# A change to a kernel

A Trainium2 kernel in raw Bass. Each change is traced through the code before it is run; then its result is given, and at the end why.

## The inputs

The reference program's inputs, by name, type and shape:

~~~text
x: float32 [32, 256, 256]
ctx_1024: float32 [32, 256, 256]
_lenS2: int32 [32]
mask_1x1xSxS2_ff0: float32 [1, 1, 256, 256]
g_xattn: float32 [2]
g_ffn: float32 [2]
L0_xattn_Wq: float32 [256, 256]
L0_xattn_Wk: float32 [256, 256]
L0_xattn_Wv: float32 [256, 256]
L0_xattn_Wd: float32 [256, 256]
L0_xattn_W1: float32 [256, 1024]
L0_xattn_b1: float32 [1024]
L0_xattn_W2: float32 [1024, 256]
L0_xattn_b2: float32 [256]
L0_xattn_g1: float32 [256]
L0_xattn_be1: float32 [256]
L0_xattn_g2: float32 [256]
L0_xattn_be2: float32 [256]
L0_ffn_clip_x: float32 [1]
L0_ffn_clip_down: float32 [1]
L0_ffn_w_gate: float32 [704, 256]
L0_ffn_w_up: float32 [704, 256]
L0_ffn_w_down: float32 [256, 704]
L1_xattn_Wq: float32 [256, 1024]
L1_xattn_Wk: float32 [256, 1024]
L1_xattn_Wv: float32 [256, 1024]
L1_xattn_Wo: float32 [1024, 256]
L1_ffn_w_gate: float32 [768, 256]
L1_ffn_w_up: float32 [768, 256]
L1_ffn_w_down: float32 [256, 768]
~~~

## The kernel

This version passes the check below. Parts that the changes do not touch are left out, as marked.

~~~python
import concourse.bass as bass
from concourse import mybir
from contextlib import ExitStack
F32 = mybir.dt.float32
F32R = mybir.dt.float32r
BF16 = mybir.dt.bfloat16
I8 = mybir.dt.int8
I16 = mybir.dt.int16
ALU = mybir.AluOpType
ACT = mybir.ActivationFunctionType
AX = mybir.AxisListType
P = 128
B, S, D = 32, 256, 256
TT = S // P
DT = D // P
H = 16
FF = 1024
FT = FF // P
EPS = 1e-5
LOWEST = -3.4028234e38
def raw(ap):
    return ap.bitcast(F32)
class Tiles:
# ... lines 24 to 30 left out
    def sem(self, name):
        self.sems.append(self.nc.alloc_semaphore(f"{self.prefix}_{name}"))
        return self.sems[-1]
    def loop_sem(self, name):
        self.primed.append(self.sem(name))
        return self.primed[-1]
# ... lines 37 to 46 left out
def matmul_split(nc, out, pairs, start=True, stop=True):
    n = len(pairs)
    for k, ((w_hi, w_lo), (x_hi, x_lo)) in enumerate(pairs):
        nc.tensor.matmul(out, w_lo, x_hi, start=start and k == 0, stop=False)
        nc.tensor.matmul(out, w_hi, x_lo, start=False, stop=False)
        last = nc.tensor.matmul(out, w_hi, x_hi, start=False, stop=stop and k == n - 1)
    return last
# ... lines 54 to 74 left out
class Body:
    def __init__(self, i, c, n=None):
        self.i, self.c, self.n = i, c, n
    def on(self, off):
        return self.n is None or 0 <= self.n + off < B
# ... lines 80 to 84 left out
    def at(self, off=0):
        return lambda per, k: self.value(2 * per, (self.c + off) * per + k + 1)
    def alternate(self, off):
        return lambda k: self.value(16, (self.c + off) // 2 * 16 + k + 1)
    def par(self, off=0):
        return (self.c + off) % 2
# ... lines 91 to 100 left out
def attention_layer(nc, prefix, x_in, ctx_in, x_out, xn_out, w, gate, absmax, ident, eps_tile, minus_half, dh, ffn):
# ... lines 102 to 104 left out
    VW = 32 if ffn else dh
    ZH = P // VW
    ZT = H // ZH
    VG = H * VW // 512
    STEPS = H // 2 * TT
    ZS = ZH // 2 * TT
    QS = STEPS // QT
    ZB = 2 if ffn else 4
    EB, PB, SB = 2, 4, 4
    SC = 2
    MB = 3
# ... lines 116 to 135 stand in the diff
        split = lambda name, shape: (t.sb(name + "_hi", shape, F32R), t.sb(name + "_lo", shape, F32R))
        wq, wk = split("wq", [P, DT, H * dh]), split("wk", [P, DT, H * dh])
        wv = split("wv", [P, DT, H * VW])
        wo = split("wo", [P, ZT, D])
        k_blocks = t.sb("k_blocks", [P, 2, QT, HPT, S], F32R)
        if ffn:
            w1, w2 = split("w1", [P, DT, FF]), split("w2", [P, FT, D])
            mask = t.sb("mask", [P, TT, S])
            b1 = t.sb("b1", [P, FT])
            rows = {n: t.sb(n, [P, D]) for n in ("b2", "g1", "be1", "g2", "be2")}
        with ExitStack() as inner:
            ti = Tiles(nc, inner, prefix + "w")
            names = ["Wq", "Wk", "Wv", "Wo"] + (["W1", "W2"] if ffn else [])
            shapes = {"Wq": [P, DT, H * dh], "Wk": [P, DT, H * dh], "Wv": [P, DT, H * dh], "Wo": [P, ZT, D],
                      "W1": [P, DT, FF], "W2": [P, FT, D]}
# ... lines 151 to 153 left out
            with nc.Block() as block:
                @block.sync
                def _(sp):
                    for n in ("Wq", "Wk", "Wv"):
                        sp.dma_start(stage[n][:], w[n].rearrange("(k p) n -> p k n", p=P)).then_inc(loaded[n], 16)
                    if ffn:
                        sp.wait_ge(zeroed, 1)
                        src = w["Wo"].rearrange("(g j d) n -> j d g n", j=ZH, d=dh)
                        for j in range(ZH):
                            sp.dma_start(stage["Wo"][VW * j:VW * j + dh, :, :], src[j]).then_inc(loaded["Wo"], 16)
# ... lines 164 to 166 left out
                        with nc.allow_non_contiguous_dma(reason="one load of 1024 elements"):
# ... lines 168 to 174 left out
                def _(dve):
                    if ffn:
                        nc.vector.memset(stage["Wo"][:], 0.0).then_inc(zeroed, 1)
                        nc.vector.memset(raw(wv[0][:]), 0.0).then_inc(zeroed, 1)
                        nc.vector.memset(raw(wv[1][:]), 0.0).then_inc(zeroed, 1)
                    nc.vector.memset(raw(k_blocks[:]), 0.0)
# ... lines 181 to 183 left out
                    for n, (name, dst) in enumerate([("Wq", wq), ("Wk", wk), ("Wv", wv), ("Wo", wo)] +
                                                    ([("W1", w1), ("W2", w2)] if ffn else [])):
                        src, hi, lo = stage[name][:], dst[0][:], dst[1][:]
                        if name == "Wv" and ffn:
                            dve.wait_ge(zeroed, 3)
                            src = src.rearrange("p k (h d) -> p (k h) d", d=dh)
                            hi, lo = (a.rearrange("p k (h v) -> p (k h) v", v=VW)[:, :, 0:dh] for a in (hi, lo))
                        dve.wait_ge(loaded[name], 16 * (ZH if name == "Wo" and ffn else 1))
                        nc.vector.tensor_copy(hi, src).then_inc(hi_ready, 1)
                        dve.wait_ge(hi_ready, n + 1)
                        nc.vector.tensor_tensor(lo, src, raw(hi), ALU.subtract)
        x, ctx, x_res = t.sb("x", [P, 2, TT, D]), t.sb("ctx", [P, 2, TT, D]), t.sb("x_res", [P, 2, TT, D])
        stats = t.sb("stats", [P, LNS, TT, 6])
        mean_var = t.sb("mean_var", [P, LNS, TT, 2])
        var_eps = t.sb("var_eps", [P, LNS, TT])
        rstd = t.sb("rstd", [P, LNS, TT])
        xn = t.sb("xn", [P, 2, TT, D])
        xT, cT = split("xT", [P, DT, S]), split("cT", [P, DT, S])
        QB = 2 if ffn else 1
        qT = split("qT", [P, QB, QT, S])
        kT = t.sb("kT", [P, 2, QT, S], F32R) if ffn else None
        v = t.sb("v", [P, 2, TT, H * VW])
        scores_masked = t.sb("scores_masked", [P, EB, 2, S]) if ffn else None
        row_max, minus_max = t.sb("row_max", [P, SB, 2]), t.sb("minus_max", [P, SB, 2])
        exps = t.sb("exps", [P, EB, 2, S])
        sums, inv_sums = t.sb("sums", [P, SB, 2]), t.sb("inv_sums", [P, SB, 2])
        probs = t.sb("probs", [P, PB, 2, S])
        pT = t.sb("pT", [P, ZB, TT, ZH, S])
        zT = split("zT", [P, ZT, S])
        x_new, xn_new = t.sb("x_new", [P, 2, TT, D]), t.sb("xn_new", [P, 2, TT, D])
        tile_max = t.sb("tile_max", [P, 1])
        if ffn:
            x5, x5_b2 = t.sb("x5", [P, TT, D]), t.sb("x5_b2", [P, TT, D])
            x5T = split("x5T", [P, DT, S])
            hid = t.sb("hid", [P, 2, 2, S])
            hT = split("hT", [P, FT, S])
            y = t.sb("y", [P, TT, D])
        ps_scores = [t.ps(f"ps_scores{i}", [P, 2, S]) for i in range(SC)]
        ps_pT = [t.ps(f"ps_pT{i}", [P, TT, 2, P]) for i in range(2)]
        ps_z = t.ps("ps_z", [P, 512])
        ps_misc = [t.ps(f"ps_misc{i}", [P, 512]) for i in range(MB)]
# ... lines 225 to 231 stand in the diff
        (xn_done, scores_full, scores_free, max_done, minus_max_done, exp_done, inv_done, probs_done, pT_full, pT_done,
         z_full, z_hi_done, z_done, x_new_done, xn_new_done, absmax_step, wait_carried, sp_wait_carried, xn_new_normal) = (t.loop_sem(x) for x in (
             "xn_done", "scores_full", "scores_free", "max_done", "minus_max_done", "exp_done", "inv_done", "probs_done",
             "pT_full", "pT_done", "z_full", "z_hi_done", "z_done", "x_new_done", "xn_new_done", "absmax_step",
             "wait_carried", "sp_wait_carried", "xn_new_normal"))
        if ffn:
            hT_done = [t.loop_sem(f"hT_done{g}") for g in range(FT // 2)]
            x5_normal, x5_step, x5_done, x5_b2_done, y_normal, y_step, y_done = (t.loop_sem(x) for x in (
                "x5_normal", "x5_step", "x5_done", "x5_b2_done", "y_normal", "y_step", "y_done"))
# ... lines 241 to 244 left out
        def step(body, r):
            return body.on(-1 if r < 0 else 0), r % STEPS
        def evacuate_pT(eng, copy, body, s):
# ... lines 248 to 251 left out
            eng.wait_ge(pT_full, body.at()(STEPS, s - 3 + 1))
            if r % ZS == 0:
                eng.wait_ge(z_full, body.at(-1 if s < 3 else 0)(ZT, z - ZB + 1))
            copy(pT[:, z % ZB, :, j:j + 2, qt * P:(qt + 1) * P], ps_pT[r % 2][:, :, :, :]).then_inc(pT_done, 1)
        with nc.Block() as block:
            @block.sync
            def _(sp):
                def fill_blocks(body, q):
                    if body.on(1):
                        sp.wait_ge(done["K0"], body.at(1)(1, 1))
                        sp.sem_inc(sp_wait_carried, 1)
                        sp.wait_ge(scores_full, body.at()(STEPS, QS * (q + 1) if body.on(0) else 0))
                        for h in range(HPT):
                            rows_h = slice(h * dh, (h + 1) * dh)
                            sp.dma_start(raw(k_blocks[rows_h, :, q, h, :]), raw(kT[rows_h, :, q, :])).then_inc(blocks_filled[q], 16)
                def body(b):
                    if b.on(2):
                        sp.wait_ge(full["CT"], b.at(0)(1, 1))
# ... lines 270 to 272 left out
                    if ffn:
                        fill_blocks(b, 0)
                    if b.on(LAST):
# ... lines 276 to 279 left out
                        sp.dma_start(xn_out_tiles[b.batch(LAST)], xn_new[:, par]).then_inc(xn_stored[par], 16)
                    if b.on(0):
                        sp.wait_ge(x_new_done, b.at(-2)(1, 1))
                        sp.dma_start(x_res[:, b.par()], x_tiles[b.batch(0)]).then_inc(res_loaded[b.par()], 16)
                    if ffn:
                        fill_blocks(b, 1)
                run_bodies(sp, body)
                for par in range(2):
                    sp.wait_ge(x_stored[par], 16 * (B // 2) + 1)
                    sp.wait_ge(xn_stored[par], 16 * (B // 2) + 1)
# ... lines 290 to 305 stand in the diff
                            last = nc.tensor.transpose(out[:, d * S + tt * P:d * S + (tt + 1) * P],
                                                       src[:, tt, d * P:(d + 1) * P], ident[:])
                    return last
                def project(out, wt, src, tile0):
                    for j in range(2):
                        c = slice((tile0 + j) * P, (tile0 + j + 1) * P)
                        last = matmul_split(nc, out[:, j * S:(j + 1) * S],
# ... lines 313 to 327 stand in the diff
                        last = transposes(out, ctx[:, par])
                    elif m == "XT":
                        pe.wait_ge(xn_done, at(TT, TT))
                        last = transposes(out, xn[:, par])
                    elif m == "X5":
                        pe.wait_ge(x5_done, at(1, 1))
                        last = transposes(out, x5)
                    elif m[0] == "Q":
                        pe.wait_ge(done["XT"], at(1, 1))
                        last = project(out, wq, xT, 2 * int(m[1]))
                    elif m[0] == "K":
                        pe.wait_ge(done["CT"], at(1, 1))
                        last = project(out, wk, cT, 2 * int(m[1]))
                    elif m[0] == "V":
                        pe.wait_ge(done["CT"], at(1, 1))
                        tt, g = int(m[1]) // VG, int(m[1]) % VG
                        c, n = slice(tt * P, (tt + 1) * P), slice(g * 512, (g + 1) * 512)
# ... lines 345 to 363 stand in the diff
                            g, qt = s // TT, s % TT
                            q_tile, h0 = 2 * g // HPT, 2 * g % HPT
                            if s % (2 * QS) == 0:
                                pe.wait_ge(done[f"Q{q_tile // 2}"], b.at()(1, 1))
                                if not ffn:
                                    pe.wait_ge(done[f"K{q_tile // 2}"], b.at()(1, 1))
                            if ffn and s % QS == 0:
                                pe.wait_ge(blocks_filled[q_tile], b.at()(16 * HPT, 16 * HPT))
                            pe.wait_ge(scores_free, b.at()(STEPS, s - SC + 1))
                            c = slice(qt * P, (qt + 1) * P)
                            qb = b.par() if ffn else 0
                            matmul_split(nc, ps_scores[s % SC][:, :, :],
                                         [((qT[0][:, qb, q_tile, c], qT[1][:, qb, q_tile, c]),
                                           [k_blocks[:, half, q_tile, h0:h0 + 2, :] for half in range(2)])]
                                         ).then_inc(scores_full, 1)
                        exists, r = step(b, s - 3)
                        if exists:
                            pe.wait_ge(probs_done, b.at()(STEPS, s - 3 + 1))
                            pe.wait_ge(pT_done, b.at()(STEPS, s - 3 - 1))
# ... lines 383 to 388 left out
                        if exists and r % ZS == ZS - 1:
                            z, off = r // ZS, -1 if s < 4 else 0
                            pe.wait_ge(pT_done, b.at()(STEPS, s - 4 + 1))
                            if z == 0:
                                for m in done:
                                    if m[0] == "V":
                                        pe.wait_ge(done[m], b.at(off)(1, 1))
                            pe.wait_ge(z_done, b.at(off)(ZT, z))
                            vp = v[:, b.par(off)]
                            for kt in range(TT):
                                for j in range(ZH):
                                    h = z * ZH + j
# ... lines 401 to 409 stand in the diff
                whole = bank[:, :].rearrange("p (j s) -> p j s", j=2)
                if m[0] == "Q":
                    return [(qT[half][:, b.par(off) if ffn else 0, 2 * int(m[1]):2 * int(m[1]) + 2, :], whole)]
                if m[0] == "K" and ffn:
                    return [(kT[:, half, :, :], whole)]
                if m[0] == "K":
                    return [(k_blocks[h * dh:(h + 1) * dh, half, 2 * int(m[1]):2 * int(m[1]) + 2, h, :],
                             whole[h * dh:(h + 1) * dh]) for h in range(HPT)]
                return [({"XT": xT, "CT": cT, "X5": x5T if ffn else None}[m][half][:, :, :], whole)]
            @block.scalar
            def _(act):
                def outlet(b, m, off):
                    at = b.at(off)
                    act.wait_ge(full[m], at(1, 1))
                    if m[0] == "H":
                        g = int(m[1])
                        act.wait_ge(hT_done[(g - 2) % 4], at(1, 1) if g >= 2 else at(1, 0))
                        for j in range(2):
                            ins = nc.scalar.activation(hid[:, g % 2, j, :], ps_misc[bank_of[m]][:, j * S:(j + 1) * S], ACT.Relu,
                                                       bias=b1[:, 2 * g + j:2 * g + j + 1], scale=1.0)
                        ins.then_inc(done[m], 1)
                        return
                    if m == "XT":
                        act.wait_ge(full[LAST_Q], at(1, 0))
                    elif m == "CT":
                        act.wait_ge(full[LAST_K], at(1, 0))
                        act.wait_ge(full[LAST_V], at(1, 0))
                    elif m == "X5":
                        act.wait_ge(full["H3"], at(1, 0))
                    elif m == "K0" and ffn:
                        for q in range(QT):
                            act.wait_ge(blocks_filled[q], at(16 * HPT, 0))
                    elif m[0] == "Q" and ffn:
                        act.wait_ge(scores_full, b.at(off - 1)(STEPS, 0))
                    else:
                        act.wait_ge(scores_full, b.at(off - 1)(STEPS, 2 * QS * (int(m[1]) + 1)))
                    for dst, bank in destination(b, m, off, 0):
                        ins = nc.scalar.copy(dst, bank)
                    ins.then_inc(hi[m], 1)
                def body(b):
                    for s in range(STEPS):
                        if ffn:
                            evacuate_pT(act, nc.scalar.copy, b, s)
                        exists, r = step(b, s - 5)
                        if exists and r % ZS == ZS - 1:
                            z, off = r // ZS, -1 if s < 5 else 0
                            act.wait_ge(z_full, b.at(off)(ZT, z + 1))
# ... lines 457 to 464 stand in the diff
                            act.wait_ge(minus_max_done, b.at()(STEPS, s + 1))
                            act.wait_ge(probs_done, b.at()(STEPS, s - EB + 1))
                            for h in range(2):
                                nc.scalar.activation(exps[:, s % EB, h, :], src[:, h, :], ACT.Exp,
                                                     bias=minus_max[:, s % SB, h:h + 1], scale=1.0,
                                                     accum_out=sums[:, s % SB, h:h + 1]).then_inc(exp_done, 1)
                            if not ffn:
                                act.wait_ge(exp_done, b.at()(2 * STEPS, 2 * s + 2))
                                act.sem_inc(scores_free, 1)
                run_bodies(act, body)
            @block.vector
            def _(dve):
                def carry_wait():
                    dve.sem_inc(wait_carried, 1)
                def statistics(b, off, n, src):
                    for tt in range(TT):
                        nc.vector.bn_stats(stats[:, n, tt, :], src[:, tt, :]).then_inc(stats_done[n], 1)
                    dve.wait_ge(stats_done[n], b.at(off)(TT, TT))
                    carry_wait()
                    for tt in range(TT):
                        nc.vector.bn_aggr(mean_var[:, n, tt, :], stats[:, n, tt, :]).then_inc(mean_var_done[n], 1)
                def normalize(b, off, n, dst, src, ready):
                    dve.wait_ge(rstd_done[n], b.at(off)(1, 1))
                    for tt in range(TT):
                        nc.vector.tensor_scalar(dst[:, tt, :], src[:, tt, :], mean_var[:, n, tt, 0:1],
                                                rstd[:, n, tt:tt + 1], ALU.subtract, ALU.mult).then_inc(ready, 1)
                    dve.wait_ge(ready, b.at(off)(TT, TT))
                def outlet(b, m, off):
                    at = b.at(off)
                    if m[0] == "H":
                        g = int(m[1])
                        dve.wait_ge(done[m], at(1, 1))
                        dve.wait_ge(full["Y"], at(1, 0))
                        nc.vector.tensor_copy(hT[0][:, 2 * g:2 * g + 2, :], hid[:, g % 2]).then_inc(hi[m], 1)
                        dve.wait_ge(hi[m], at(1, 1))
                        nc.vector.tensor_tensor(hT[1][:, 2 * g:2 * g + 2, :], hid[:, g % 2], raw(hT[0][:, 2 * g:2 * g + 2, :]),
                                                ALU.subtract).then_inc(hT_done[g], 1)
                    elif m[0] == "V":
                        tt, g = int(m[1]) // VG, int(m[1]) % VG
                        dve.wait_ge(full[m], at(1, 1))
                        dve.wait_ge(z_full, b.at(off - 1)(ZT, 0))
                        nc.vector.tensor_copy(v[:, b.par(off), tt, g * 512:(g + 1) * 512],
                                              ps_misc[bank_of[m]][:, :]).then_inc(done[m], 1)
                    else:
                        dve.wait_ge(hi[m], at(1, 1))
                        for (dst, bank), (high, _) in zip(destination(b, m, off, 1), destination(b, m, off, 0)):
                            ins = nc.vector.tensor_tensor(dst, bank, raw(high), ALU.subtract)
                        ins.then_inc(done[m], 1)
                def background(b, s):
                    if s == LN_Y[0] and b.on(-2):
                        dve.wait_ge(full["Y"], b.at(-2)(1, 1))
                        dve.wait_ge(x5_b2_done, b.at(-2)(1, 1))
                        nc.vector.tensor_tensor(flat(y[:]), ps_misc[bank_of["Y"]][:, :], flat(x5_b2[:]), ALU.add).then_inc(done["Y"], 1)
                        dve.wait_ge(done["Y"], b.at(-2)(1, 1))
                        statistics(b, -2, 2, y)
                    if s == LN_Y[1] and b.on(-2):
                        normalize(b, -2, 2, y, y, y_normal)
                    if s == LN_O[0] and b.on(-1):
                        dve.wait_ge(full["O"], b.at(-1)(1, 1))
                        statistics(b, -1, 1, ps_misc[bank_of["O"]][:, :].rearrange("p (t d) -> p t d", d=D))
                    if s == LN_O[1] and b.on(-1):
                        dve.wait_ge(full["X5"], b.at(-1)(1, 0))
                        dve.wait_ge(x5_b2_done, b.at(-1)(1, 0))
                        normalize(b, -1, 1, x5, ps_misc[bank_of["O"]][:, :].rearrange("p (t d) -> p t d", d=D), x5_normal)
                        dve.sem_inc(done["O"], 1)
                    if s == LN_X[0] and b.on(1):
                        dve.wait_ge(x_loaded[b.par(1)], b.alternate(1)(16))
                        statistics(b, 1, 0, x[:, b.par(1)])
                    if s == LN_X[1] and b.on(1):
                        dve.wait_ge(full["XT"], b.at(0)(1, 0))
                        if ffn:
                            dve.wait_ge(x5_done, b.at(0)(1, 0))
                        normalize(b, 1, 0, xn[:, b.par(1)], x[:, b.par(1)], xn_done)
                    if s == LN_OUT[0] and b.on(LAST):
# ... lines 539 to 541 left out
                        if ffn:
                            dve.wait_ge(y_done, at(1, 1))
                            src = flat(y[:])
                        else:
                            dve.wait_ge(full["O"], at(1, 1))
                            src = ps_misc[bank_of["O"]][:, :]
                        nc.vector.scalar_tensor_tensor(flat(x_new[:, par]), src, gate, flat(x_res[:, par]),
                                                       ALU.mult, ALU.add).then_inc(x_new_done, 1)
                        dve.wait_ge(x_new_done, at(1, 1))
                        if not ffn:
                            dve.sem_inc(done["O"], 1)
                        statistics(b, LAST, LNS - 1, x_new[:, par])
                    if s == LN_OUT[1] and b.on(LAST):
# ... lines 555 to 563 left out
                def body(b):
                    for s in range(STEPS):
                        if b.on(0):
                            qt, e, r = s % TT, s % EB, s % SB
                            dve.wait_ge(scores_full, b.at()(STEPS, s + 1))
                            dve.wait_ge(exp_done, b.at()(2 * STEPS, 2 * (s - EB + 1)))
                            if ffn:
# ... lines 571 to 576 left out
                                dve.wait_ge(max_done, b.at()(2 * STEPS, 2 * s + 2))
# ... lines 578 to 581 left out
                                nc.vector.tensor_reduce(minus_max[:, r, :], ps_scores[s % SC][:, :, :], axis=AX.X,
                                                        op=ALU.max, negate=True).then_inc(minus_max_done, 1)
                        exists, r = step(b, s - 1)
                        if exists:
                            dve.wait_ge(exp_done, b.at()(2 * STEPS, 2 * (s - 1) + 2))
                            dve.wait_ge(probs_done, b.at()(STEPS, s - 1 - SB + 1))
                            nc.vector.reciprocal(inv_sums[:, r % SB, :], sums[:, r % SB, :]).then_inc(inv_done, 1)
                        if not ffn:
                            evacuate_pT(dve, nc.vector.tensor_copy, b, s)
                        exists, r = step(b, s - 5)
                        if exists and r % ZS == ZS - 1:
                            z, off = r // ZS, -1 if s < 5 else 0
# ... lines 594 to 601 stand in the diff
            @block.gpsimd
            def _(pool):
                def inverse_deviation(b, off, n):
                    pool.wait_ge(mean_var_done[n], b.at(off)(TT, TT))
                    nc.gpsimd.tensor_tensor(var_eps[:, n, :], mean_var[:, n, :, 1], eps_tile[:], ALU.add).then_inc(var_eps_done[n], 1)
                    pool.wait_ge(var_eps_done[n], b.at(off)(1, 1))
                    nc.gpsimd.tensor_tensor(rstd[:, n, :], var_eps[:, n, :], minus_half[:], ALU.pow).then_inc(rstd_done[n], 1)
                def body(b):
                    row = lambda n: rows[n][:].unsqueeze(1).broadcast_to([P, TT, D])
                    for s in range(STEPS):
                        exists, r = step(b, s - 1)
                        if exists:
                            pool.wait_ge(inv_done, b.at()(STEPS, s - 1 + 1))
                            pool.wait_ge(pT_full, b.at()(STEPS, s - 1 - PB + 1))
                            nc.gpsimd.tensor_tensor(probs[:, r % PB], exps[:, r % EB],
                                                    inv_sums[:, r % SB, :].unsqueeze(2).broadcast_to([P, 2, S]),
                                                    ALU.mult).then_inc(probs_done, 1)
                        for n, off, slots in ((0, 1, LN_X), (1, -1, LN_O), (2, -2, LN_Y), (LNS - 1, LAST, LN_OUT)):
                            if s == slots[0] and b.on(off):
                                inverse_deviation(b, off, n)
                        if s == LN_O[1] and b.on(-1):
                            at = b.at(-1)
                            pool.wait_ge(x5_normal, at(TT, TT))
                            nc.gpsimd.tensor_tensor(x5[:], x5[:], row("g1"), ALU.mult).then_inc(x5_step, 1)
                            pool.wait_ge(x5_step, at(2, 1))
# ... lines 627 to 632 stand in the diff
                        if s == LN_Y[1] and b.on(-2):
                            at = b.at(-2)
                            pool.wait_ge(y_normal, at(TT, TT))
                            nc.gpsimd.tensor_tensor(y[:], y[:], row("g2"), ALU.mult).then_inc(y_step, 1)
                            pool.wait_ge(y_step, at(1, 1))
                            nc.gpsimd.tensor_tensor(y[:], y[:], row("be2"), ALU.add).then_inc(y_done, 1)
                run_bodies(pool, body)
RMAX = bass.bass_isa.ReduceOp.max
def linker(eng, sem):
# ... lines 642 to 674 left out
def ffn0(nc, x_in, xn_in, x_out, w, gate, absmax, scales, ident):
# ... lines 676 to 678 left out
    CH = 512
    CT = CH // P
# ... lines 681 to 683 left out
    with ExitStack() as outer:
# ... lines 685 to 687 left out
        wdT = t.sb("wdT", [P, IT, D], BF16)
        out_scale = {n: t.sb("out_scale_" + n, [P, IT]) for n in ("gate", "up")}
        down_row = t.sb("down_row", [P, D])
        with ExitStack() as inner:
            ti = Tiles(nc, inner, "f0w")
            stage = {"gate": ti.sb("stage_gate", [P, IT, D]), "up": ti.sb("stage_up", [P, IT, D]),
# ... lines 694 to 704 left out
            with nc.Block() as block:
# ... lines 706 to 740 left out
                def _(pe):
                    for m, (n, k) in enumerate(blocks):
# ... lines 743 to 745 left out
                        for j in range(IT):
                            src = bf[n][:, k, j * P:(j + 1) * P] if n == "down" else bf[n][:, j, k * P:(k + 1) * P]
                            last = nc.tensor.transpose(ps[m % 2][:, j, :], src, ident_bf[:])
# ... lines 749 to 754 left out
                def _(act):
                    for m, (n, k) in enumerate(blocks):
                        act.wait_ge(full, m + 1)
                        dst = wdT[:, :, k * P:(k + 1) * P] if n == "down" else wT[n][:, k, :].rearrange("p (j q) -> p j q", q=P)
                        nc.scalar.copy(dst, ps[m % 2][:, 0:IT, :]).then_inc(evacuated, 1)
        h = t.sb("h", [P, IT, B * S])
        with ExitStack() as inner:
            ti = Tiles(nc, inner, "f0u")
            xn = ti.sb("xn", [P, 2, CT, D])
            x8 = ti.sb("x8", [P, CT, D], I8)
            xb = ti.sb("xb", [P, CT, D], BF16)
# ... lines 766 to 771 left out
            xn_loaded = [ti.loop_sem(f"xn_loaded{i}") for i in range(2)]
            xn_used = [ti.loop_sem(f"xn_used{i}") for i in range(2)]
            x8_done, xb_done, xT_full, xT_done, gate_full, up_full, silu_done, h_done, max_done, wait_carried = (ti.loop_sem(x) for x in (
                "x8_done", "xb_done", "xT_full", "xT_done", "gate_full", "up_full", "silu_done", "h_done", "max_done",
                "wait_carried"))
            tiles = xn_in.rearrange("b (t p) d -> (b t) p d", p=P).rearrange("(c t) p d -> c p t d", t=CT)
            ti.prime()
            with nc.Block() as block:
                @block.sync
                def _(sp):
                    with sp.Fori(0, NC // 2) as i:
                        for par in range(2):
                            sp.wait_ge(xn_used[par], i + 1)
                            sp.dma_start(xn[:, par], tiles[2 * i + par]).then_inc(xn_loaded[par], 16)
                @block.tensor
                def _(pe):
                    with pe.Fori(0, NC // 2) as i:
                        for par in range(2):
# ... lines 790 to 792 left out
                            for d in range(DT):
                                for tt in range(CT):
                                    last = nc.tensor.transpose(ps_x[:, d, tt * P:(tt + 1) * P], xb[:, tt, d * P:(d + 1) * P], ident_bf[:])
                            last.then_inc(xT_full, 1)
                            pe.wait_ge(xT_done, at(1, 1))
                            for j in range(IT):
                                pe.wait_ge(h_done, at(IT, j - 2) if j >= 3 else at(IT, 0))
                                for n, bank, full in (("gate", ps_g, gate_full), ("up", ps_u, up_full)):
                                    for k in range(DT):
                                        last = nc.tensor.matmul(bank[j % 3][:], wT[n][:, k, j * P:(j + 1) * P], xT[:, par, k, :],
# ... lines 803 to 805 left out
                def _(act):
                    with act.Fori(0, NC // 2) as i:
                        for par in range(2):
                            at = batch_counter(i, par)
                            act.wait_ge(xT_full, at(1, 1))
                            nc.scalar.copy(xT[:, par], ps_x[:]).then_inc(xT_done, 1)
# ... lines 812 to 841 left out
        with ExitStack() as inner:
# ... lines 843 to 845 left out
            x_old = ti.sb("x_old", [P, 2, TT, D])
            x_new = ti.sb("x_new", [P, 2, TT, D])
            ps = [ti.ps(f"ps{i}", [P, TT, D]) for i in range(2)]
            x_loaded, x_used, x_stored = ([ti.loop_sem(f"{n}{i}") for i in range(2)] for n in ("x_loaded", "x_used", "x_stored"))
            row_done, h8_done, hb_done, full, y_done, x_new_done = (ti.loop_sem(x) for x in (
# ... lines 851 to 854 left out
            with nc.Block() as block:
# ... lines 856 to 862 left out
                def _(act):
                    with act.Fori(0, B // 2) as i:
                        for par in range(2):
# ... lines 866 to 868 left out
                            nc.scalar.copy(hb[:, par], h8[:, par]).then_inc(hb_done, 1)
# ... lines 870 to 874 left out
                def _(pe):
                    with pe.Fori(0, B // 2) as i:
                        for par in range(2):
# ... lines 878 to 880 left out
                            for tt in range(TT):
                                for j in range(IT):
                                    last = nc.tensor.matmul(ps[par][:, tt, :], hb[:, par, j, tt * P:(tt + 1) * P], wdT[:, j, :],
# ... lines 884 to 886 left out
                def _(dve):
# ... lines 888 to 892 left out
                    with dve.Fori(0, B // 2) as i:
                        for par in range(2):
# ... lines 895 to 899 left out
                            nc.vector.tensor_tensor(x_new[:, par], ps[par][:], down_row[:].unsqueeze(1).broadcast_to([P, TT, D]), ALU.mult).then_inc(y_done, 1)
# ... lines 901 to 905 left out
def split_weight_blocks(nc, prefix, w_dram, wT, down, ident):
    RT, W = (DT, 768) if down else (6, D)
    CT = W // P
    BLOCK = 32
    NBL = RT * W // BLOCK
    with ExitStack() as ctx:
# ... lines 912 to 916 left out
        loaded, chain, deq_done, full, hi_done, lo_done = (t.sem(x) for x in (
            "loaded", "chain", "deq_done", "full", "hi_done", "lo_done"))
        blocks = [(r, c) for c in range(CT) for r in range(RT)]
        with nc.Block() as block:
# ... lines 921 to 926 left out
            def _(dve):
# ... lines 928 to 937 left out
                for m in range(len(blocks) // 4):
                    dve.wait_ge(hi_done, m + 1)
                    nc.vector.tensor_tensor(flat4(wT[1], m), ps[m % 2][:], raw(flat4(wT[0], m)), ALU.subtract).then_inc(lo_done, 1)
# ... lines 941 to 951 left out
            def _(act):
                for m in range(len(blocks) // 4):
                    act.wait_ge(full, m + 1)
                    nc.scalar.copy(flat4(wT[0], m), ps[m % 2][:]).then_inc(hi_done, 1)
def ffn1(nc, x_in, xn_in, x_out, w, up_dram, gate, absmax, scales, ident):
# ... lines 957 to 961 left out
    def quantized_product(prefix, name, column, keep):
        with ExitStack() as ctx:
# ... lines 964 to 966 left out
            xn = t.sb("xn", [P, 2, TT, D])
            x16 = t.sb("x16", [P, TT, D], I16)
# ... lines 969 to 973 left out
            xn_loaded, stored = ([t.loop_sem(f"{n}{k}") for k in range(2)] for n in ("xn_loaded", "stored"))
            xn_used = [t.loop_sem(f"xn_used{k}") for k in range(2)]
            x16_done, xi_done, xT_full, xT_hi_done, xT_lo_done, full, out_done, max_done, wait_carried = (t.loop_sem(x) for x in (
                "x16_done", "xi_done", "xT_full", "xT_hi_done", "xT_lo_done", "full", "out_done", "max_done", "wait_carried"))
            G = IT // 2
            tiles = xn_in.rearrange("b (t p) d -> b p t d", p=P)
            t.prime()
            with nc.Block() as block:
# ... lines 982 to 986 left out
                def _(sp):
                    with sp.Fori(0, NC // 2) as i:
                        for par in range(2):
                            sp.wait_ge(xn_used[par], i + 1)
                            sp.dma_start(xn[:, par], tiles[2 * i + par]).then_inc(xn_loaded[par], 16)
                @block.tensor
                def _(pe):
                    with pe.Fori(0, NC // 2) as i:
                        for par in range(2):
# ... lines 996 to 998 left out
                            for d in range(DT):
                                for tt in range(TT):
                                    last = nc.tensor.transpose(ps_x[:, d, tt * P:(tt + 1) * P], xn[:, par, tt, d * P:(d + 1) * P], ident[:])
                            last.then_inc(xT_full, 1)
                            pe.wait_ge(xT_lo_done, at(1, 1))
                            for g in range(G):
                                if g == 0:
                                    pe.wait_ge(out_done, at(G, 0))
                                for j in range(2):
                                    c = slice((2 * g + j) * P, (2 * g + j + 1) * P)
# ... lines 1009 to 1013 left out
                def _(act):
                    with act.Fori(0, NC // 2) as i:
                        for par in range(2):
# ... lines 1017 to 1019 left out
                            nc.scalar.copy(xT[0][:], ps_x[:]).then_inc(xT_hi_done, 1)
# ... lines 1021 to 1034 left out
                def _(dve):
                    with dve.Fori(0, NC // 2) as i:
                        for par in range(2):
# ... lines 1038 to 1045 left out
                            nc.vector.tensor_tensor(xT[1][:], ps_x[:], raw(xT[0][:]), ALU.subtract).then_inc(xT_lo_done, 1)
# ... lines 1047 to 1057 left out
    with ExitStack() as outer:
# ... lines 1059 to 1062 left out
        with ExitStack() as ctx:
# ... lines 1064 to 1068 left out
            g16_done, sig_done, s16_done, out_done, max_done, wait_carried = (ti.loop_sem(x) for x in (
# ... lines 1070 to 1100 left out
        with ExitStack() as ctx:
# ... lines 1102 to 1105 left out
            up_loaded = [ti.loop_sem(f"up_loaded{k}") for k in range(2)]
            up_used = [ti.loop_sem(f"up_used{k}") for k in range(2)]
            s2u_done, a16_done, u16_done, out_done, max_done, wait_carried = (ti.loop_sem(x) for x in (
# ... lines 1109 to 1147 left out
        with ExitStack() as ctx:
            ti = Tiles(nc, ctx, "f1c")
            wT = (ti.sb("wT_hi", [P, IT, D], F32R), ti.sb("wT_lo", [P, IT, D], F32R))
# ... lines 1151 to 1153 left out
            x_old, x_new = ti.sb("x_old", [P, TT, D]), ti.sb("x_new", [P, TT, D])
            ps = [ti.ps(f"ps{k}", [P, TT, D]) for k in range(2)]
            out_scale = scales[:, 15:16]
            out_scale_done, x_loaded, x_stored, o16_done, o_hi_done, o_lo_done, full, x_new_done = (ti.loop_sem(x) for x in (
# ... lines 1158 to 1161 left out
            with nc.Block() as block:
# ... lines 1163 to 1181 left out
                def _(pe):
                    with pe.Fori(0, NC // 2) as i:
                        for par in range(2):
# ... lines 1185 to 1187 left out
                            for tt in range(TT):
                                c = slice(tt * P, (tt + 1) * P)
                                last = matmul_split(nc, ps[par][:, tt, :], [((o_hi[:, k, c], o_lo[:, k, c]), (wT[0][:, k, :], wT[1][:, k, :]))
# ... lines 1191 to 1193 left out
                def _(dve):
                    nc.vector.tensor_scalar(out_scale, so, 1.0 / 65536.0, gate, ALU.mult, ALU.mult).then_inc(out_scale_done, 1)
                    dve.wait_ge(out_scale_done, 2)
                    with dve.Fori(0, NC // 2) as i:
                        for par in range(2):
# ... lines 1199 to 1203 left out
                            nc.vector.tensor_tensor(o_lo[:], o16[:], raw(o_hi[:]), ALU.subtract).then_inc(o_lo_done, 1)
# ... lines 1205 to 1208 left out
def program(nc, a, out, stop=9):
    def dram(name, shape, dt=F32):
        return nc.dram_tensor(name, shape, dt, kind="Internal").ap()
    x1, xn1 = dram("x1", [B, S, D]), dram("xn1", [B, S, D])
    with ExitStack() as ctx:
# ... lines 1214 to 1226 left out
        x2 = out if stop == 2 else dram("x2", [B, S, D])
# ... lines 1228 to 1232 left out
        x3, xn3 = (out if stop == 3 else dram("x3", [B, S, D])), dram("xn3", [B, S, D])
# ... lines 1234 to 1246 left out
def kernel(**inputs):
# ... lines 1248 to 1252 left out
    for name in _INPUTS:
        arrays[f"in_{name}"] = np.ascontiguousarray(inputs[name])
        args[name] = nc.dram_tensor(f"in_{name}", arrays[f"in_{name}"].shape, F32, kind="ExternalInput").ap()
    out = nc.dram_tensor("out_x", [B, S, D], F32, kind="ExternalOutput").ap()
    program(nc, args, out)
    return run_bass_kernel_spmd(nc, [arrays], core_ids=[0]).results[0]["out_x"]
~~~

## The check

Each version is built for the chip and then run in the instruction-level simulator with its race detector on. The run must end, and the outputs must be finite and agree with the reference within bounds. A version can fail by a data race, a semaphore race, a deadlock, NaN or inf, wrong values, a read of memory that it has not written, or a refusal by the build. The simulator fills memory that was never written with NaN and refuses most reads of bytes that still belong to an earlier tile.

## Change 1, to the kernel above

~~~diff
--- before.py
+++ after.py
@@ -116,20 +116,21 @@
     LNS = 4 if ffn else 2
     LAST = -2 if ffn else -1
     if ffn:
-        granules = [(1, "CT", 1), (1, "Y", -2), (2, "Y1", -2), (3, "K0", 1), (4, "V0", 1), (5, "O", -1), (6, "V1", 1),
-                    (10, "X5", -1), (11, "XT", 1), (12, "H0", -1), (13, "Q0", 1), (13, "H1", -1), (14, "H2", -1),
-                    (15, "H3", -1)]
-        LN_X, LN_O, LN_Y, LN_OUT = (9, 10), (6, 7), (3, 4), (8, 11)
+        granules = [(0, "H2", -2, 0), (1, "H3", -2, 1), (2, "Y", -2, 2), (3, "CT", 1, 0), (4, "Y", -2, 2), (5, "O", -1, 1),
+                    (6, "O", -1, 1), (7, "K0", 1, 0), (8, "Y", -2, 2), (9, "Y", -2, 2), (10, "V0", 1, 1), (11, "X5", -1, 2),
+                    (11, "XT", 1, 0), (12, "V1", 1, 1), (13, "H0", -1, 2), (14, "Q0", 1, 0), (15, "H1", -1, 1)]
+        LN_X, LN_O, LN_Y, LN_OUT, ADD_B2 = (9, 10), (7, 8), (10, 11), (14, 15), 12
     else:
-        granules = [(0, "K3", 0), (0, "Q3", 0), (1, "CT", 1), (3, "XT", 1), (3, "K0", 1), (5, "Q0", 1), (5, "O", -1),
-                    (6, "V0", 1), (7, "K1", 1), (8, "Q1", 1), (9, "V1", 1), (10, "V2", 1), (11, "K2", 1), (12, "Q2", 1),
-                    (13, "V3", 1)]
-        LN_X, LN_O, LN_Y, LN_OUT = (0, 1), (None, None), (None, None), (6, 7)
-    banked = [(m, off) for _, m, off in granules if m != "Y1"]
-    bank_of = {m: k % MB for k, (m, _) in enumerate(banked)}
-    bank_of["Y1"] = bank_of.get("Y")
-    outlets = [((s + 1) % STEPS, m if m != "Y1" else "Y", off - (s + 1) // STEPS) for s, m, off in granules if m != "Y"]
-    in_slot = lambda table, s: [(m, off) for slot, m, off in table if slot == s]
+        granules = [(0, "K3", 0, 0), (1, "V2", 0, 1), (2, "Q3", 0, 0), (3, "V3", 0, 1), (3, "XT", 1, 2), (4, "CT", 1, 0),
+                    (5, "O", -1, 2), (6, "Q0", 1, 1), (7, "K0", 1, 0), (8, "O", -1, 2), (9, "O", -1, 2), (10, "K1", 1, 1),
+                    (11, "O", -1, 2), (11, "Q1", 1, 0), (12, "V0", 1, 1), (13, "K2", 1, 2), (14, "Q2", 1, 0), (15, "V1", 1, 1)]
+        LN_X, LN_O, LN_Y, LN_OUT, ADD_B2 = (0, 1), (None, None), (None, None), (12, 13), None
+    parts = {}
+    for place, (_, m, _, _) in enumerate(granules):
+        parts.setdefault(m, []).append(place)
+    bank_of = {m: bank for _, m, _, bank in granules}
+    outlets = [((s + 1) % STEPS, m, off - (s + 1) // STEPS)
+               for s, m, off, _ in (granules[places[-1]] for places in parts.values())]
     LAST_K, LAST_Q, LAST_V = f"K{QG - 1}", f"Q{QG - 1}", f"V{TT * VG - 1}"
     with ExitStack() as outer:
         t = Tiles(nc, outer, prefix)
@@ -225,7 +226,7 @@
         each_parity = lambda name: [t.loop_sem(f"{name}{k}") for k in range(2)]
         x_loaded, ctx_loaded, res_loaded, x_stored, xn_stored = (each_parity(x) for x in (
             "x_loaded", "ctx_loaded", "res_loaded", "x_stored", "xn_stored"))
-        full, hi, done = ({m: t.loop_sem(f"{kind}_{m}") for m, _ in banked} for kind in ("full", "hi", "done"))
+        full, hi, done = ({m: t.loop_sem(f"{kind}_{m}") for m in parts} for kind in ("full", "hi", "done"))
         stats_done, mean_var_done, var_eps_done, rstd_done = ([t.loop_sem(f"{x}{k}") for k in range(LNS)] for x in (
             "stats_done", "mean_var_done", "var_eps_done", "rstd_done"))
         blocks_filled = [t.loop_sem(f"blocks_filled{q}") for q in range(QT)] if ffn else None
@@ -290,16 +291,14 @@
             @block.tensor
             def _(pe):
                 def wait_for_bank(b, m):
-                    k = [name for name, _ in banked].index(m)
-                    users = [j for j in range(len(banked)) if j % MB == k % MB]
-                    back, j = 0, users.index(k)
+                    users = [name for name in parts if bank_of[name] == bank_of[m]]
+                    back, j = 0, users.index(m)
                     while True:
                         back, j = (back, j - 1) if j else (back + 1, len(users) - 1)
-                        name, off = banked[users[j]]
+                        off = granules[parts[users[j]][0]][2]
                         if b.n is None or b.n - back + off < B:
                             break
-                    pe.wait_ge(done[name], b.at(off - back)(1, 1))
-                    return ps_misc[k % MB]
+                    pe.wait_ge(done[users[j]], b.at(off - back)(1, 1))
                 def transposes(out, src):
                     for d in range(DT):
                         for tt in range(TT):
@@ -313,15 +312,20 @@
                                             [((wt[0][:, k, c], wt[1][:, k, c]), (src[0][:, k, :], src[1][:, k, :]))
                                              for k in range(DT)])
                     return last
-                def token_rows(out, src, wt, tiles, token_tiles):
-                    for tt in token_tiles:
-                        c = slice(tt * P, (tt + 1) * P)
-                        last = matmul_split(nc, out[:, tt * D:(tt + 1) * D],
-                                            [((src[0][:, k, c], src[1][:, k, c]), (wt[0][:, k, :], wt[1][:, k, :]))
-                                             for k in range(tiles)])
-                    return last
-                def granule(b, m, off):
-                    out = wait_for_bank(b, m) if m != "Y1" else ps_misc[bank_of["Y"]]
+                def tiles_of_part(tiles, part, of):
+                    per_row = of // TT
+                    first = part % per_row * (tiles // per_row)
+                    return part // per_row, range(first, first + tiles // per_row)
+                def token_rows(out, src, wt, tiles, part, of):
+                    tt, ks = tiles_of_part(tiles, part, of)
+                    c = slice(tt * P, (tt + 1) * P)
+                    return matmul_split(nc, out[:, tt * D:(tt + 1) * D],
+                                        [((src[0][:, k, c], src[1][:, k, c]), (wt[0][:, k, :], wt[1][:, k, :])) for k in ks],
+                                        start=ks[0] == 0, stop=ks[-1] == tiles - 1)
+                def granule(b, m, off, part, of):
+                    if part == 0:
+                        wait_for_bank(b, m)
+                    out = ps_misc[bank_of[m]]
                     at, par = b.at(off), b.par(off)
                     if m == "CT":
                         pe.wait_ge(ctx_loaded[par], b.alternate(off)(16))
@@ -345,19 +349,17 @@
                         last = matmul_split(nc, out[:, :], [((cT[0][:, k, c], cT[1][:, k, c]), (wv[0][:, k, n], wv[1][:, k, n]))
                                                             for k in range(DT)])
                     elif m == "O":
-                        pe.wait_ge(z_done, at(ZT, ZT))
-                        last = token_rows(out, zT, wo, ZT, range(TT))
+                        pe.wait_ge(z_done, at(ZT, tiles_of_part(ZT, part, of)[1][-1] + 1))
+                        last = token_rows(out, zT, wo, ZT, part, of)
                     elif m[0] == "H":
                         pe.wait_ge(done["X5"], at(1, 1))
                         last = project(out, w1, x5T, 2 * int(m[1]))
                     elif m == "Y":
-                        for g in range(FT // 2):
+                        for g in range((tiles_of_part(FT, part, of)[1][-1] + 1) // 2):
                             pe.wait_ge(hT_done[g], at(1, 1))
-                        token_rows(out, hT, w2, FT, [0])
-                        return
-                    elif m == "Y1":
-                        last = token_rows(out, hT, w2, FT, [1])
-                    last.then_inc(full["Y" if m == "Y1" else m], 1)
+                        last = token_rows(out, hT, w2, FT, part, of)
+                    if part == of - 1:
+                        last.then_inc(full[m], 1)
                 def body(b):
                     for s in range(STEPS):
                         if b.on(0):
@@ -401,9 +403,9 @@
                                     last = nc.tensor.matmul(ps_z[VW * j:VW * (j + 1), 0:S], vp[:, kt, h * VW:(h + 1) * VW],
                                                             pT[:, z % ZB, kt, j, :], start=kt == 0, stop=kt == TT - 1)
                             last.then_inc(z_full, 1)
-                        for m, off in in_slot(granules, s):
-                            if b.on(off):
-                                granule(b, m, off)
+                        for place, (slot, m, off, _) in enumerate(granules):
+                            if slot == s and b.on(off):
+                                granule(b, m, off, parts[m].index(place), len(parts[m]))
                 run_bodies(pe, body)
             def destination(b, m, off, half):
                 bank = ps_misc[bank_of[m]]
@@ -457,8 +459,8 @@
                             if z == 0:
                                 act.wait_ge(full["O"], b.at(off)(1, 0))
                             nc.scalar.copy(zT[0][:, z, :], ps_z[:, 0:S]).then_inc(z_hi_done, 1)
-                        for m, off in in_slot(outlets, s):
-                            if b.on(off) and m[0] not in "VOY":
+                        for slot, m, off in outlets:
+                            if slot == s and b.on(off) and m[0] not in "VOY":
                                 outlet(b, m, off)
                         if b.on(0):
                             src = scores_masked[:, s % EB] if ffn else ps_scores[s % SC]
@@ -594,8 +596,8 @@
                             dve.wait_ge(z_hi_done, b.at(off)(ZT, z + 1))
                             nc.vector.tensor_tensor(zT[1][:, z, :], ps_z[:, 0:S], raw(zT[0][:, z, :]),
                                                     ALU.subtract).then_inc(z_done, 1)
-                        for m, off in in_slot(outlets, s):
-                            if b.on(off) and m not in ("O", "Y"):
+                        for slot, m, off in outlets:
+                            if slot == s and b.on(off) and m not in ("O", "Y"):
                                 outlet(b, m, off)
                         background(b, s)
                 run_bodies(dve, body)
@@ -627,6 +629,7 @@
                             nc.gpsimd.tensor_tensor(x5[:], x5[:], row("be1"), ALU.add).then_inc(x5_step, 1)
                             pool.wait_ge(x5_step, at(2, 2))
                             nc.gpsimd.tensor_tensor(x5[:], x5[:], xn[:, b.par(-1)], ALU.add).then_inc(x5_done, 1)
+                        if s == ADD_B2 and b.on(-1):
                             pool.wait_ge(x5_done, b.at(-1)(1, 1))
                             pool.wait_ge(done["Y"], b.at(-1)(1, 0))
                             nc.gpsimd.tensor_tensor(x5_b2[:], x5[:], row("b2"), ALU.add).then_inc(x5_b2_done, 1)
~~~

### Trace

1. The diff, in order.
   - Granule tables: four fields (slot, name, offset, bank). Y and O are now cut into parts; H2 and H3 move to offset -2. LN slots move and `ADD_B2` is new. `parts`, `bank_of` and `outlets` are rebuilt.
   - Semaphores `full`, `hi`, `done` are keyed on `parts`.
   - `wait_for_bank` lists users by bank and no longer returns the bank.
   - `token_rows` covers one part, with `start`/`stop` set per part; `granule` increments `full[m]` only after the last part.
   - The PE, ACT and DVE loops select by slot. The pool adds b2 at `ADD_B2`.

2. Sizes. Without ffn, names run to Q3, K3 and V3. `project` takes two tiles per granule, so there are 8 Q tiles and QS = 16/8 = 2. V0..V3 with TT = 2 give VG = 2, so H·VW = 1024 and VW = 64. Hence ZH = 2, ZT = 8, ZS = 1·2 = 2, STEPS = 16, SC = 2. With ffn: VW = 32, ZH = 4, ZT = 4, ZS = 4, VG = 1.

3. Parts of Y (ffn). `tiles_of_part(8, part, 4)`: per_row = 2, so parts 0..3 give (row 0, k 0-3), (row 0, k 4-7), (row 1, k 0-3), (row 1, k 4-7). `start=ks[0] == 0` sets the start flag on parts 0 and 2 only. The Trainium skill's PSUM page says that a first matmul clears the written-bits of the whole bank on its quadrants. Could part 2 spoil row 0? Row 0 has had its last addition in part 1, and only bits are cleared, not data. Could another granule touch bank 2 between slots 2 and 9? Bank 2 holds Y (2, 4, 8, 9), X5 (11) and H0 (13), so none does. Closed by the table.

4. Parts of O. With ffn, two parts: per_row = 1, each a whole row of 4 tiles, slots 5 and 6, bank 1. Other bank 1 slots are 1, 10, 12 and 15. Without ffn, four parts in slots 5, 8, 9 and 11, each half a row of 8 tiles. Bank 2 there holds XT (3), O, and K2 (13), so no other granule enters mid-group. The accumulation itself is sound.

5. Y data (ffn). Part 0 at slot 2 waits for `hT_done` 0 and 1; part 1 at slot 4 waits for all four. H0 and H1 are issued at slots 13 and 15 with offset -1; H2 and H3 at slots 0 and 1 of the next body with offset -2, the same batch. Outlets fall at slots 14, 0, 1 and 2, through `off - (s + 1) // STEPS`; H1 becomes slot 0, offset -2. All precede part 1. Is x5T kept until H3? The X5 outlet waits `full["H3"], at(1, 0)`, the previous batch's H3, issued at slot 1 before X5 at slot 11. Closed.

6. LN slots (ffn). DVE at slot 10 waits for `full["Y"]` (PE slot 9) and for `x5_b2_done` of offset -2, which the pool gave at slot 12 of the preceding body. The pool at slot 12 waits for `done["Y"]`, from DVE slot 10. X5 in bank 2 at PE slot 11 waits for the same `done["Y"]`. DVE slot 10 needs only scores up to PE slot 10. V0 in bank 1 at slot 10 waits for `done["O"]` from DVE slot 8. No cycle there.

7. Reuse of zT. With O spread over later slots, who holds back the next batch's writes into zT? ACT has, per slot, `exists, r = step(b, s - 5)`, `if exists and r % ZS == ZS - 1`, then `if z == 0: act.wait_ge(full["O"], b.at(off)(1, 0))` before `nc.scalar.copy(zT[0][:, z, :], ps_z[:, 0:S])`. The wait protects the data. On which slot does it stand, and when is it met?
   - ffn: z = 0 at r = 3, s = 8. O ends at PE slot 6. Met.
   - no ffn: z = 0 at r = 1, s = 6. O of the preceding batch now ends at PE slot 11.

8. Is it really that O? For body c at s = 6, off = 0, so the value is count c plus the primed one: `(self.c + 0) * 1 + 0 + 1` = c + 1. DVE's own wait for O in the same body is `at(1, 1)` with LAST = -1: (c - 1) + 1 + 1 = c + 1. The same value, so ACT at slot 6 of body c waits for the O granule of batch c - 1. That is the table row `(11, "O", -1, 2)`, the only part that reaches `if part == of - 1: last.then_inc(full[m], 1)`. For c = 0 the primed value suffices, and `b.on(-1)` skips O. From c = 1 the wait is real.

9. Can PE reach slot 11 with ACT held at slot 6? PE at the head of each slot has `pe.wait_ge(scores_free, b.at()(STEPS, s - SC + 1))`. At s = 8 this asks for 8 - 2 + 1 = 7 steps of this body freed, steps 0 to 6. Without ffn, the printed release is ACT's `act.sem_inc(scores_free, 1)` after the two Exps of the slot, below the z copy and the outlets in the same slot. ACT held at the top of slot 6 has freed steps 0 to 5, six in all. PE therefore gets through slots 6 and 7 and stops at slot 8 before its scores, with only part 0 of O (slot 5) issued. Parts 1, 2 and 3, at slots 8, 9 and 11, lie behind that wait in the same instruction stream.

10. Can anything else break the circle? `full["O"]` has one printed increment, PE's. `scores_free` has no other printed increment without ffn; DVE's left-out lines 571 to 576 stand under `if ffn`. ACT runs in order, so the Exps of slot 6 cannot overtake its wait. In the old table O stood wholly at slot 5, so ACT slot 6 was met by PE slot 5; even slot 7 would be in time. Slot 11 needs ACT through slot 9 (11 - 2). The circle is ACT slot 6 → PE slot 11 → PE slot 8 → ACT slot 6, on every schedule.

11. Remaining places, without ffn. DVE at LN_OUT slot 12 waits for `full["O"]`, and K2 in bank 2 at slot 13 waits for `done["O"]` from it; that order would work if O ended. V2 and V3 move to slots 1 and 3 of their own body (offset 0), with outlets at DVE slots 2 and 4; the first z product is at PE slot 5 and waits on every V. No earlier fault shows there.

12. Weighing. Accumulation by parts, bank choice and the ffn timetable hold. The layer without ffn has a certain circular wait in the second batch: the guard that keeps zT until O is done now sits five slots ahead of O's last part, while PE may run only two score buffers ahead of ACT. The forecast is a hang, before any output can be compared.

Verdict before the run: it deadlocks (chance of passing: 4 in 100).

### Result

The version deadlocked.

~~~text
DeadlockException: Deadlock detected!
simulate(): machine quiescent with 23 timeline(s) still parked — deadlock:
  Core 0: DVE waits for ACT, ACT waits for PE, PE waits for DVE.
  The program has branches, so an instruction said to be still to come may never run.
  Core 0: DVE is stuck at I-11915 (TensorTensor, kernel.py:597): a1_z_hi_done (Sem176) is 9 and must be >= 10. ACT I-10752 (TensorCopy, kernel.py:461) would add 1, but ACT is stuck at it; 39 more instructions would add to it.
  Core 0: ACT is stuck at I-10752 (TensorCopy, kernel.py:461): a1_full_O (Sem118) is 1 and must be >= 2. PE I-8587 (Matmult, kernel.py:52) would add 1, but comes 108 instructions after I-8463, where PE is stuck; 5 more instructions would add to it.
  Core 0: PE is stuck at I-8463 (Matmult, kernel.py:403): a1_z_done (Sem177) is 9 and must be >= 10. DVE I-11915 (TensorTensor, kernel.py
~~~

## Trying a fix

Steps 7 to 10 found this wait: ACT at slot 6 needs `a1_full_O` 2. PE, however, is stuck already at slot 7, where the product for z = 1 needs `a1_z_done` 8 + 1 + 1 = 10. O must therefore end by PE slot 6; step 10's slot 7 is too late.

~~~diff
--- before.py
+++ after.py
@@ -123,6 +123,6 @@
     else:
         granules = [(0, "K3", 0, 0), (1, "V2", 0, 1), (2, "Q3", 0, 0), (3, "V3", 0, 1), (3, "XT", 1, 2), (4, "CT", 1, 0),
-                    (5, "O", -1, 2), (6, "Q0", 1, 1), (7, "K0", 1, 0), (8, "O", -1, 2), (9, "O", -1, 2), (10, "K1", 1, 1),
-                    (11, "O", -1, 2), (11, "Q1", 1, 0), (12, "V0", 1, 1), (13, "K2", 1, 2), (14, "Q2", 1, 0), (15, "V1", 1, 1)]
+                    (5, "O", -1, 2), (5, "O", -1, 2), (6, "O", -1, 2), (6, "O", -1, 2), (6, "Q0", 1, 1), (7, "K0", 1, 0),
+                    (10, "K1", 1, 1), (11, "Q1", 1, 0), (12, "V0", 1, 1), (13, "K2", 1, 2), (14, "Q2", 1, 0), (15, "V1", 1, 1)]
         LN_X, LN_O, LN_Y, LN_OUT, ADD_B2 = (0, 1), (None, None), (None, None), (12, 13), None
     parts = {}
~~~

O keeps its four parts, now in slots 5 and 6. The last needs z = 7, evacuated by ACT and DVE in slot 4, and precedes PE's slot 7 product, so the guard on `zT` can be met. Bank 2 still serves XT, O and K2 in that order, and the guard stays. The ffn table shows no similar circle. A race or a second wait hidden behind this early stop, likely in left-out lines, remains the main risk. Chance of passing: 80 in 100.

The patched version passed the check.

The pass confirms that the layer without ffn no longer hangs; the patched version was not run on a chip. The patch cures the fault, since the guard on `zT` stays and all four parts of O now come before the wait that held PE. It gives up the spread over slots 8, 9 and 11: two parts share slot 5 and two share slot 6. Another place to mend is the storage of `zT`; room for two batches could keep the late parts. Steps 7 to 10 found the guard and the late increment, but not the reported circle through `z_done`. That the z = 1 product falls in PE slot 7 rests on left-out lines that set `r` there; the printed wait with `s - 4 + 1` and the count of 10 in the message agree with it.

## Why change 1 failed

A wait can be met only if its increment is not itself behind that wait. The guard before the z = 0 copy asks for the whole of O, because only `if part == of - 1` lets a part increment `full["O"]`. PE's last part of O stands behind its z = 1 product, which waits for `z_done` from DVE; DVE waits for `z_hi_done` from ACT, and ACT waits at the guard. The order of the waits in the code, with the message, decides the case. Before the change O stood whole at slot 5. A chip would hang too (not run): the Trainium skill's page on hangs names unsatisfiable semaphore waits as a cause.

The trace in hindsight. The forecast was right. Steps 7 and 8 decided it: ACT's slot 6 wait for O, now at slot 11.
- Step 9: "gets through slots 6 and 7 and stops at slot 8" is false. PE stops in slot 7 on `z_done`, and the `scores_free` wait of slot 8 is never reached.
- Step 10: the circle through "PE slot 8" is in the code, but it is not the only one and not the one that stops the run; PE meets an earlier wait, and the reported circle runs through PE slot 7 and DVE. "even slot 7 would be in time" is false: that slot's z product precedes its granules, so slot 6 is the latest.
- Step 12 names the limit of "two score buffers" as what holds PE. That limit is real, but the `z_done` wait is met first.
- Step 6: "needs only scores" is false; DVE slot 10 also waits on `exp_done`.

Step 10's remark on the left-out DVE lines was inferred from their `if ffn`. The patched version passed with the ffn timetable unchanged.

To carry over. When a product is split over later slots and only its last part signals, list every wait for that signal and follow the producer's queue slot by slot up to that part, testing each wait it meets, the earliest first.
